# A change to a kernel

A Trainium2 kernel in raw Bass. Each change is traced through the code before it is run; then its result is given, and at the end why.

## The inputs

From the reference program:

~~~python
kernel_name = 'mk_decoder_preln_d2_seqx_r4_246d3b'
~~~

The reference program's inputs, by name, type and shape:

~~~text
x: float32 [4, 1024, 256]
ctx_1024: float32 [4, 77, 256]
fside_BxS2_0: float32 [4, 77]
mask_BxS2_bk0: bool [4, 77]
mask_BxS2_ff1: float32 [4, 77]
L0_attn_Wq: float32 [256, 256]
L0_attn_bq: float32 [256]
L0_attn_Wk: float32 [256, 256]
L0_attn_bk: float32 [256]
L0_attn_Wv: float32 [256, 256]
L0_attn_bv: float32 [256]
L0_attn_Wo: float32 [256, 256]
L0_attn_bo: float32 [256]
L0_attn_rel_W: float32 [3, 512]
L0_attn_rel_b: float32 [3]
L0_attn_logical_bias: float32 [16, 3]
L0_attn_gate_W: float32 [16, 256]
L0_attn_gate_b: float32 [16]
L0_xattn_Wq_w: float32 [256, 256]
L0_xattn_Wq_b: float32 [256]
L0_xattn_Wkv_w: float32 [512, 256]
L0_xattn_Wkv_b: float32 [512]
L0_xattn_out_w: float32 [256, 256]
L0_xattn_out_b: float32 [256]
L0_ffn_w_gate: float32 [1024, 256]
L0_ffn_w_up: float32 [1024, 256]
L0_ffn_w_down: float32 [256, 1024]
L1_attn_Wq: float32 [256, 1024]
L1_attn_Wk: float32 [256, 1024]
L1_attn_Wv: float32 [256, 1024]
L1_attn_Wb: float32 [256, 8]
L1_attn_Wa: float32 [256, 8]
L1_attn_A_log: float32 [8]
L1_attn_dt_bias: float32 [8]
L1_attn_Wg: float32 [256, 1024]
L1_attn_o_norm_w: float32 [128]
L1_attn_Wo: float32 [1024, 256]
L1_attn_W_fc: float32 [256, 1024]
L1_attn_W_proj: float32 [1024, 256]
L1_xattn_wq: float32 [256, 256]
L1_xattn_wk: float32 [256, 256]
L1_xattn_wv: float32 [256, 256]
L1_xattn_ln_gamma: float32 [256]
L1_xattn_ln_beta: float32 [256]
L1_xattn_dense_w: float32 [256, 256]
L1_xattn_dense_b: float32 [256]
L1_ffn_Wq: float32 [256, 256]
L1_ffn_Wk_c: float32 [256, 64]
L1_ffn_Wv_c: float32 [256, 64]
L1_ffn_Wk: float32 [64, 256]
L1_ffn_Wv: float32 [64, 256]
L1_ffn_Wo: float32 [256, 256]
L1_ffn_W_shared_in: float32 [256, 1024]
L1_ffn_W_shared_out: float32 [512, 256]
L1_ffn_W1_shared: float32 [256, 1024]
L1_ffn_W2_experts: float32 [8, 512, 256]
L1_ffn_Wg_gate: float32 [256, 2]
L1_ffn_We_gate: float32 [256, 8]
L1_ffn_group_bias: float32 [2]
L1_ffn_expert_bias: float32 [8]
L1_ffn_norm1_w: float32 [256]
L1_ffn_norm2_w: float32 [256]
~~~

## The kernel

This version passes the check below. Parts that the changes do not touch are left out, as marked.

~~~python
import numpy as np
from contextlib import ExitStack
import concourse.bass as bass
from concourse import mybir
F32 = mybir.dt.float32
BF16 = mybir.dt.bfloat16
ALU = mybir.AluOpType
ACT = mybir.ActivationFunctionType
AX = mybir.AxisListType
P = 128
B, S, D = 4, 1024, 256
T = B * S
TILES = T // P
TPB = S // P
KD = D // P
NH = 16
# ... lines 17 to 21 left out
    def __init__(self, eng, sem, per, turn=None):
        self.eng, self.sem, self.per, self.turn, self.n = eng, sem, per, turn, 0
# ... lines 24 to 36 left out
class Room:
# ... lines 38 to 41 left out
    def sb(self, name, shape, dt=F32):
        return self.ctx.enter_context(self.nc.sbuf_tensor(f"{self.stage}_{name}", shape, dt))
    def ps(self, name, shape, dt=F32):
        return self.ctx.enter_context(self.nc.psum_tensor(f"{self.stage}_{name}", shape, dt))
    def sem(self, name):
        self.sems.append(self.nc.alloc_semaphore(f"{self.stage}_{name}"))
        return self.sems[-1]
# ... lines 49 to 54 left out
def stage_pre0(nc, d):
    G = 4
# ... lines 57 to 60 left out
    NA = 4 + 3 * NH
    PAIRS = ((1, 0), (2, 0), (2, 1), (0, 1))
    with ExitStack() as ctx:
# ... lines 64 to 81 left out
        row = r.sb("row", [P, 4, D + NH + NA])
# ... lines 83 to 92 left out
        def need(eng, name, value):
            if value > 0:
                eng.wait_ge(m[name], value)
# ... lines 96 to 210 left out
            dve.tensor_scalar(bqs[:], bq[:], HD ** -0.5, None, ALU.mult).then_inc(m["consts"], 1)
# ... lines 212 to 220 left out
            dve.sem_inc(m["consts"], 1)
# ... lines 222 to 330 left out
def stage_attn0(nc, d):
# ... lines 332 to 341 left out
    with ExitStack() as ctx:
# ... lines 343 to 358 left out
        row = r.sb("row", [P, 2, D])
# ... lines 360 to 378 left out
        def need(eng, name, value):
            if not isinstance(value, int) or value > 0:
                eng.wait_ge(m[name], value)
# ... lines 382 to 486 left out
                link = Link(dve, m["chain"], 1, tile(v, z))
# ... lines 488 to 619 left out
def stage_mid0(nc, d):
# ... lines 621 to 624 left out
    with ExitStack() as ctx:
# ... lines 626 to 657 left out
        e = {n: [r.sem(f"{n}{z}") for z in range(4)] for n in ("in", "out")}
        block = ctx.enter_context(nc.Block())
        def need(eng, name, value):
            if value > 0:
                eng.wait_ge(m[name], value)
# ... lines 663 to 666 left out
        def _(sp):
# ... lines 668 to 702 left out
            for z in range(4):
                sp.wait_ge(e["out"][z], 16 * TILES // 4)
# ... lines 705 to 740 left out
        def _(dve):
# ... lines 742 to 746 left out
            dve.tensor_scalar(mskf[:], mskf[:], 1.0, 1e30, ALU.subtract, ALU.mult).then_inc(m["msk"], 1)
# ... lines 748 to 764 left out
            for tile in steps():
# ... lines 766 to 772 left out
                if t is not None:
                    dve.wait_ge(m["fb_done"], 2 * t + 2)
                    need(dve, "sub_done", t - 1)
                    dve.reduce_max(mx[:, t % 2], pr[:, t % 4], AX.X).then_inc(m["mx_done"], 1)
                t = tile(1)
                if t is not None:
                    dve.wait_ge(m["exp_done"], t + 1)
                    need(dve, "pr_done", t - 1)
                    dve.reduce_sum(sm[:, t % 2], pr[:, t % 4], AX.X).then_inc(m["sum_done"], 1)
# ... lines 782 to 805 left out
                if t is not None:
# ... lines 807 to 809 left out
                    dve.tensor_tensor(pr[:, t % 4, 0:12].rearrange("p (g h) k -> p g h k", g=2),
                                      sc[:, 0:2, 0:6 * SK].rearrange("p g (h k) -> p g h k", k=SK),
                                      bias.rearrange("p (o q) k -> p o q k", o=1).to_broadcast([P, 2, 6, SK]), ALU.add).then_inc(m["fb_done"], 1)
# ... lines 813 to 947 left out
def stage_ffn0(nc, d):
# ... lines 949 to 951 left out
    LAST = TILES + 6
    with ExitStack() as ctx:
# ... lines 954 to 972 left out
        m = {n: r.sem(n) for n in names.split()}
        e = {n: [r.sem(f"{n}{k}") for k in range(10 if n == "in" else 4)] for n in ("in", "out")}
# ... lines 975 to 977 left out
        def need(eng, name, value):
            if value > 0:
                eng.wait_ge(m[name], value)
# ... lines 981 to 984 left out
        def _(sp):
# ... lines 986 to 1003 left out
            for z in range(4):
                sp.wait_ge(e["out"][z], 16 * TILES // 4)
        @block.gpsimd
        def _(pool):
# ... lines 1008 to 1010 left out
            pool.memset(half[:], -0.5).then_inc(m["consts"], 1)
            pool.wait_ge(m["consts"], 1)
# ... lines 1013 to 1045 left out
        def _(dve):
            dve.wait_ge(m["consts"], 1)
# ... lines 1048 to 1062 left out
            for s, tile in steps():
                t = tile(4)
                if t is not None:
                    dve.wait_ge(m["h_done"], t + 1)
                    need(dve, "sh_done", t - 3)
                    dve.tensor_reduce(am[:, t % 4, 1:2], hh[:, t % 2], AX.X, ALU.max, apply_absolute_value=True).then_inc(m["hm_done"], 1)
# ... lines 1069 to 1079 left out
                if t is not None:
                    dve.wait_ge(m["xn_done"], t + 1)
                    need(dve, "sx_done", t - 3)
                    dve.tensor_reduce(am[:, t % 4, 0:1], xn[:, t % 2], AX.X, ALU.max, apply_absolute_value=True).then_inc(m["xm_done"], 1)
                    scales(t, 0, "xm_done", "xi_done", "xs_done")
                t = tile(3)
                if t is not None:
                    dve.wait_ge(m["sx_done"], t + 1)
                    dve.wait_ge(m["u_mm"], t + 1)
# ... lines 1089 to 1101 left out
        def _(act):
# ... lines 1103 to 1108 left out
            act.wait_ge(m["consts"], 1)
# ... lines 1110 to 1140 left out
        def _(pe):
            wg, wu = [two(wt[n][:]) for n in range(2)]
            wd = wt[2][:].rearrange("p (c n) -> p c n", c=KI)
            pe.wait_ge(m["consts"], 1)
# ... lines 1145 to 1148 left out
            for s, tile in steps():
                t = tile(3)
                if t is not None:
# ... lines 1152 to 1162 left out
                    ins.then_inc(m["u_mm"], 1)
# ... lines 1164 to 1190 left out
def stage_gdn_in(nc, d):
    NC = 3 * GD // 512
    with ExitStack() as ctx:
# ... lines 1194 to 1210 left out
        alr, gar, zero = r.sb("alr", [P, 2, P]), r.sb("gar", [P, 2, P]), r.sb("zero", [P, P])
# ... lines 1212 to 1216 left out
        m = {n: r.sem(n) for n in names.split()}
        steps = "in free va rstd sq va2 rstd2 xn xt_mm xt_c ab_mm ab_done qk_sq nq rq qkv_done out"
        e = {n: [r.sem(f"{n}{z}") for z in range(2)] for n in steps.split()}
        block = ctx.enter_context(nc.Block())
        PAIRS = TILES // 2
# ... lines 1222 to 1232 left out
        def _(sp):
            def load(p):
                for z in range(2):
                    hold(sp, r.passed, e["free"][z], p + 1)
                    sp.dma_start(x[:, z], d["x3"][bass.ds((p * 2 + z) * P, P), :]).then_inc(e["in"][z], 16)
# ... lines 1238 to 1244 left out
            for p, last in pairs(sp):
                if not last:
                    load(p + 1)
                for z in range(2):
# ... lines 1249 to 1251 left out
                    sp.dma_start(d["qkv"][bass.ds((p * 2 + z) * P, P), :], qkv[:, z]).then_inc(e["out"][z], 16)
# ... lines 1253 to 1259 left out
            for z in range(2):
                sp.wait_ge(e["out"][z], 16 * PAIRS)
        @block.gpsimd
        def _(pool):
            pool.memset(half[:], -0.5).then_inc(m["consts"], 1)
            pool.memset(zero[:], 0.0).then_inc(m["zeros"], 1)
            pool.wait_ge(m["consts"], 1)
# ... lines 1267 to 1281 left out
        def _(dve):
# ... lines 1283 to 1337 left out
            for p, last in pairs(dve):
# ... lines 1339 to 1341 left out
                for z in range(2):
                    dve.wait_ge(e["ab_mm"][z], p + 1)
                    dve.tensor_copy(ab[:, bass.ds(p * 2 + z, 1)].rearrange("p o c -> p (o c)"), pab[z][:]).then_inc(e["ab_done"][z], 1)
                    if last and z:
                        dve.wait_ge(e["ab_done"][0], PAIRS)
                        dve.wait_ge(e["ab_done"][1], PAIRS)
# ... lines 1348 to 1364 left out
            dve.wait_ge(m["zeros"], 1)
            for n in range(2):
                dve.tensor_tensor_scan(gar[:, n], alr[:, n], zero[:], 1.0, ALU.mult, ALU.add).then_inc(m["gar_done"], 1)
# ... lines 1368 to 1453 left out
def stage_gdn_core(nc, d):
    HG = 4
    NG = GH // HG
# ... lines 1457 to 1460 left out
    with ExitStack() as ctx:
# ... lines 1462 to 1474 left out
        tm, um, xm, x5 = [r.sb(n, [P, GH, W32]) for n in ("tm", "um", "xm", "x5")]
# ... lines 1476 to 1478 left out
        st, sd = r.sb("S", [P, GH, DK]), r.sb("Sd", [P, GH, DK])
# ... lines 1480 to 1486 left out
        m = {n: r.sem(n) for n in names.split()}
# ... lines 1488 to 1492 left out
        def need(eng, name, value):
            if not isinstance(value, int) or value > 0:
                eng.wait_ge(m[name], value)
# ... lines 1496 to 1560 left out
        def _(pool):
# ... lines 1562 to 1569 left out
            pool.memset(t64[:], 0.0).then_inc(m["consts"], 1)
# ... lines 1571 to 1622 left out
        def _(act):
# ... lines 1624 to 1626 left out
            for c, q, a, x in steps(act):
# ... lines 1628 to 1668 left out
                if c is not None:
                    output(1)
                    act.wait_ge(m["o_c"], c * NG + 2 * NG)
                    act.dma_start(d["o"][bass.ds(c * P, P), :], o[:, x % 2].rearrange("p h e -> p (h e)")).then_inc(m[f"out{x % 2}"], 16)
# ... lines 1673 to 1678 left out
            for z in range(2):
                act.wait_ge(m[f"out{z}"], 16 + 16 * TILES // 2)
        @block.vector
        def _(dve):
            dve.memset(st[:], 0.0).then_inc(m["s_done"], NG)
            for c, q, a, x in steps(dve):
                if x == -1:
                    dve.wait_ge(m["w_in"], 32)
                def residual(g):
# ... lines 1688 to 1690 left out
                    dve.tensor_tensor(rr[:, gs(g)], vv[:, x % 2, gs(g)], pk[g][:], ALU.subtract).then_inc(m["r_done"], 1)
# ... lines 1692 to 1771 left out
        def _(pe):
# ... lines 1773 to 1775 left out
            for c, q, a, x in steps(pe):
                if x == -1:
                    pe.wait_ge(m["consts"], 1)
# ... lines 1779 to 1872 left out
                def results(g):
                    need(pe, "dl_done", c * NG + g + 1)
                    for h in range(g * HG, g * HG + HG):
                        ins = pe.matmul(po[g][:, h % HG], att[:, 1 + x % 4, h], dl[:, h], start=False, stop=h % HG == HG - 1)
                    ins.then_inc(m["o_mm"], 1)
                    if x == TPB - 1:
                        pe.sem_inc(m["ds_done"], 1)
                        return
                    if g == 0:
                        need(pe, "kp_done", c + 1)
                    for h in range(g * HG, g * HG + HG):
                        ins = pe.matmul(pk[g][:, h % HG], kp[:, x % 4, h], dl[:, h], start=True, stop=True)
                    ins.then_inc(m["ds_done"], 1)
# ... lines 1886 to 1940 left out
def stage_gdn_out(nc, d):
    FF = 1024
    KF = FF // P
    PAIRS = TILES // 2
    with ExitStack() as ctx:
# ... lines 1946 to 1958 left out
        no, ro = r.sb("no", [P, 2, GH]), r.sb("ro", [P, 2, GH])
# ... lines 1960 to 1970 left out
        m = {n: r.sem(n) for n in names.split()}
        e = {n: [r.sem(f"{n}{k}") for k in range(3 if n == "x_in" else 2)] for n in ("x_in", "o_in", "out")}
        block = ctx.enter_context(nc.Block())
        both = lambda v: v.rearrange("p z n -> p (z n)")
        def need(eng, name, value):
            if value > 0:
                eng.wait_ge(m[name], value)
# ... lines 1978 to 1990 left out
        def _(sp):
# ... lines 1992 to 2022 left out
            for n in range(2):
                sp.wait_ge(e["out"][n], 16 * PAIRS // 2)
        @block.gpsimd
        def _(pool):
            pool.memset(eps[:, 0], 1e-5)
            pool.memset(eps[:, 1], 1e-6)
            pool.memset(half[:], -0.5).then_inc(m["consts"], 1)
            pool.wait_ge(m["consts"], 1)
            for pair in rounds():
# ... lines 2032 to 2054 left out
                if p is not None:
                    pool.wait_ge(m["nv_done"], p + 1)
                    need(pool, "on_done", 2 * p)
                    pool.tensor_tensor(both(ro[:]), both(no[:]), half[:], ALU.pow).then_inc(m["ro_done"], 1)
        @block.vector
        def _(dve):
            dve.wait_ge(m["consts"], 1)
            for pair in rounds():
# ... lines 2063 to 2117 left out
                if p is not None:
                    need(dve, "ro_done", p)
                    for z in range(2):
                        dve.wait_ge(m["sq_done"], 2 * p + z + 1)
                        dve.reduce_sum(no[:, z], sq[:, z].rearrange("p (h e) -> p h e", e=DK), AX.X).then_inc(m["no_done"], 1)
# ... lines 2123 to 2190 left out
        def _(pe):
# ... lines 2192 to 2228 left out
            def project(p, z):
# ... lines 2230 to 2232 left out
                pe.wait_ge(m["xm_done"], 2 * min(p + 1, PAIRS - 1) + z + 1)
# ... lines 2234 to 2274 left out
def stage_lin(nc, d):
    SK = 77
    NKV = D + NH
    TURN = 13
    LAST = TILES + TURN + 4
    with ExitStack() as ctx:
# ... lines 2281 to 2286 left out
        same = r.sb("same", [P, KD, NKV])
# ... lines 2288 to 2304 left out
        py = [r.ps(f"py{n}", [P, 512]) for n in range(2)]
# ... lines 2306 to 2308 left out
        m = {n: r.sem(n) for n in names.split()}
        e = {n: [r.sem(f"{n}{k}") for k in range(6 if n == "xr_in" else 4)] for n in ("x_in", "a_in", "xr_in", "att_out", "z_out", "src_out")}
        block = ctx.enter_context(nc.Block())
        def need(eng, name, value):
            if value > 0:
                eng.wait_ge(m[name], value)
# ... lines 2315 to 2320 left out
        def _(sp):
# ... lines 2322 to 2340 left out
            for s, tile in steps():
# ... lines 2342 to 2345 left out
                if j is not None:
# ... lines 2347 to 2350 left out
                    sp.dma_start(a[:, j % 4], rows[j * P:(j + 1) * P, :]).then_inc(e["a_in"][j % 4], 16)
# ... lines 2352 to 2360 left out
                if j is not None:
                    sp.wait_ge(m["z_done"], j + 1)
                    sp.dma_start(d["x5"][j * P:(j + 1) * P, :], z_[:, j % 4]).then_inc(e["z_out"][j % 4], 16)
# ... lines 2364 to 2367 left out
            for n in range(4):
                sp.wait_ge(e["z_out"][n], 16 * TILES // 4)
                sp.wait_ge(e["src_out"][n], 16 * TILES // 4)
        @block.gpsimd
        def _(pool):
# ... lines 2373 to 2378 left out
            pool.memset(half[:], -0.5).then_inc(m["consts"], 1)
            pool.wait_ge(m["consts"], 1)
# ... lines 2381 to 2409 left out
        def _(dve):
            dve.wait_ge(m["consts"], 1)
# ... lines 2412 to 2565 left out
        def _(pe):
# ... lines 2567 to 2594 left out
            pe.wait_ge(m["consts"], 1)
            for s, tile in steps():
# ... lines 2597 to 2626 left out
                if j is not None:
                    pe.wait_ge(e["a_in"][j % 4], 16 * (j // 4) + 16)
# ... lines 2629 to 2641 left out
def stage_pre1(nc, d):
    G = 4
# ... lines 2644 to 2648 left out
    with ExitStack() as ctx:
# ... lines 2650 to 2662 left out
        row = r.sb("row", [P, 2, G, D])
# ... lines 2664 to 2669 left out
        m = {n: r.sem(n) for n in names.split()}
        block = ctx.enter_context(nc.Block())
        def need(eng, name, value):
            if value > 0:
                eng.wait_ge(m[name], value)
# ... lines 2675 to 2723 left out
        def _(dve):
# ... lines 2725 to 2732 left out
            def rest(k):
# ... lines 2734 to 2736 left out
                dve.tensor_tensor(qr[:, k % 4], qf[:, k % 4], parts[:, k % 4, 0], ALU.subtract).then_inc(m["qr_done"], 1)
            def last(k):
                dve.wait_ge(m["p1_done"], k + 1)
                dve.wait_ge(m["qr_done"], k + 1)
                dve.tensor_tensor(parts[:, k % 4, 2], qr[:, k % 4], parts[:, k % 4, 1], ALU.subtract).then_inc(m["p2_done"], 1)
# ... lines 2742 to 2750 left out
        def _(act):
# ... lines 2752 to 2762 left out
            def row_copy(i, s):
# ... lines 2764 to 2766 left out
                act.activation(row[:, i % 2, s], rowp[:], ACT.Copy).then_inc(m["row_done"], 1)
# ... lines 2768 to 2843 left out
def stage_attn1(nc, d):
# ... lines 2845 to 2847 left out
    QT = W // P
    GC = GR * HD
# ... lines 2850 to 2855 left out
    with ExitStack() as ctx:
# ... lines 2857 to 2869 left out
        row = r.sb("row", [P, 2, QT, GC])
# ... lines 2871 to 2875 left out
        m = {n: r.sem(n) for n in names.split()}
# ... lines 2877 to 2929 left out
        def _(sp):
            def load_v(v, w):
                sp.dma_start(vs[:], d["v1"][bass.ds((v * 2 + w // 2) * S, S), :].rearrange("(n p) c -> p n c", p=P)).then_inc(m["vs_in"], 16)
            def negated_maxima(v, w):
                it = v * BODY + w
                pause(sp, "nt_done", it + 1)
                sp.dma_start(d["mx1"][bass.ds(it * 3, 3)].rearrange("a s i -> s a i"), nt[:]).then_inc(m["nt_out"], 16)
# ... lines 2937 to 2939 left out
            def store(v, w):
# ... lines 2941 to 2943 left out
                sp.dma_start(d["at1"][bass.ds(u * S + (w % 2) * W, W), :].rearrange("(t p) c -> p t c", p=P),
                             row[:, w % 2]).then_inc(m[f"out{w % 2}"], 16)
# ... lines 2946 to 2969 left out
        def _(pool):
# ... lines 2971 to 2977 left out
            def split(it):
# ... lines 2979 to 2982 left out
                pool.tensor_tensor(nr[:], nf[:], nt[:, 0], ALU.subtract).then_inc(m["nr_done"], 1)
# ... lines 2984 to 2986 left out
                pool.tensor_tensor(nt[:, 2], nr[:], nt[:, 1], ALU.subtract).then_inc(m["nt_done"], 1)
# ... lines 2988 to 2998 left out
        def _(dve):
            def row_maxima(v, w, n):
                for j in range(4 * n, 4 * n + 4):
                    number = (v * BODY + w) * 4 * NB + j
                    pause(dve, "max_mm", number + 1)
                    dve.reduce_max(mx[w % 2][:].rearrange("p h t a -> p (h t a)")[:, j:j + 1], bank(("row", number))[:], AX.X).then_inc(m["max_done"], 1)
            def negate(v, w):
                pause(dve, "max_done", (v * BODY + w + 1) * 4 * NB)
                dve.tensor_reduce(nm[:].rearrange("p (h t) -> p h t", h=GR), mx[w % 2][:], AX.X, ALU.max, negate=True).then_inc(m["nm_done"], 1)
# ... lines 3008 to 3011 left out
            def normalise(v, w):
# ... lines 3013 to 3016 left out
                dve.reciprocal(rs[:], o[:, :, :, HD:HD + 1]).then_inc(m["chain"], 1)
                pause(dve, "chain", it + 1)
                pause(dve, f"out{w % 2}", (v * 2 + w // 2) * 16)
                dve.tensor_tensor(row[:, w % 2].rearrange("p t (h e) -> p t h e", e=HD), o[:, :, :, 0:HD],
                                  rs[:].to_broadcast([P, QT, GR, HD]), ALU.mult).then_inc(m["row_done"], 1)
# ... lines 3022 to 3128 left out
def stage_moe(nc, d):
    HID = 512
    KH = HID // P
    NG, NE = 2, 8
    NL = NG + NE
    TOPK = 2
    BIG = 1e30
    ROUND = 12582912.0
    PAIRS = TILES // 2
    HALF = PAIRS // 2
    HT = TILES // 2
    ZERO_ROWS = NE * REGION
    SL = SLOTS
    with ExitStack() as ctx:
# ... lines 3143 to 3152 left out
        off, slot_no, slot_row = r.sb("off", [P, 2, 2, NE]), r.sb("slot_no", [P, SL]), r.sb("slot_row", [P, 2, SL])
        half = r.sb("half", [P, 2])
        zero = r.sb("zero", [P, HID])
# ... lines 3156 to 3158 left out
        acc = r.sb("acc", [P, TILES, D])
        junk = r.sb("junk", [P, 2, D])
        ssq, va, rs = [r.sb(n, [P, 2, 2]) for n in ("ssq", "va", "rs")]
        ssq2, va2, rs2 = [r.sb(n, [P, 2, 2]) for n in ("ssq2", "va2", "rs2")]
        sil, hidt, hid = r.sb("sil", [P, 2, HID]), r.sb("hidt", [P, 2, KH, 2 * P]), r.sb("hid", [P, 4, HID])
        lg, gm, em, dif, ex = r.sb("lg", [P, 2, NL]), r.sb("gm", [P, 2, 1]), r.sb("em", [P, 2, 1]), r.sb("dif", [P, 2, NL]), r.sb("ex", [P, 2, NL])
        ing, sm, pe_ = r.sb("ing", [P, 2, NE]), r.sb("sm", [P, 2, 2]), r.sb("pe", [P, 2, NE])
# ... lines 3166 to 3174 stand in the diff
        padf = r.sb("padf", [P, NE])
# ... lines 3176 to 3182 stand in the diff
        few = r.ps("few", [P, 64])
# ... lines 3184 to 3193 stand in the diff
        def need(eng, name, value):
            if value > 0:
                eng.wait_ge(m[name], value)
        def steps():
            yield None, 0
            for i in range(PAIRS):
                yield i, i + 1 if i + 1 < PAIRS else None
        def tail(s):
            n = s - SL - 4
            c, k = n // 4, n % 4
            return (c, k) if 0 <= c < HALF else None
        @block.sync
        def _(sp):
            def load_pair(p):
# ... lines 3208 to 3211 left out
                for z in range(2):
                    sp.dma_start(a[:, p % 2, z].rearrange("p (h c) -> p h c", h=4), d["at1"].rearrange("(u s) c -> u s c", s=S)
                                 [b * 4:b * 4 + 4, (ih * 2 + z) * P:(ih * 2 + z + 1) * P, :].rearrange("h p c -> p h c")).then_inc(e["a_in"][p % 2], 16)
                    sp.dma_start(src[:, p % 2, z], d["src1"][(p * 2 + z) * P:(p * 2 + z + 1) * P, :]).then_inc(e["a_in"][p % 2], 16)
            def pad(h):
                sp.wait_ge(m["table_done"], h + 1)
# ... lines 3218 to 3238 stand in the diff
            sp.dma_start(ident[:], d["ident"]).then_inc(m["id_in"], 16)
            load_pair(0)
            sp.dma_start(wo[:], rows_in(d["L1_ffn_Wo"])).then_inc(m["wo_in"], 16)
            sp.dma_start(n1[:], d["L1_ffn_norm1_w"].partition_broadcast(P)).then_inc(m["n1_in"], 16)
# ... lines 3243 to 3249 left out
            sp.dma_start(wso[:], rows_in(d["L1_ffn_W_shared_out"])).then_inc(m["wso_in"], 16)
            sp.dma_start(earlier[:], d["before"].partition_broadcast(P)).then_inc(m["const_in"], 16)
            sp.dma_start(upto[:], d["moe_upto"].partition_broadcast(P)).then_inc(m["const_in"], 16)
            sp.dma_start(upper[:], d["moe_upper"]).then_inc(m["const_in"], 16)
# ... lines 3254 to 3262 stand in the diff
            for i, nxt in steps():
                if nxt is not None and nxt + 1 < PAIRS and nxt >= 1:
                    load_pair(nxt + 1)
                if i == HALF + 1:
                    pad(0)
            for s in range(3):
                load_rows(s)
            for s in range(LAST):
                if s == 2:
# ... lines 3272 to 3284 stand in the diff
        def _(pool):
            pool.memset(ones[:], 1.0)
            pool.memset(zero[:], 0.0)
            pool.memset(half[:], -0.5).then_inc(m["consts"], 1)
            pool.wait_ge(m["consts"], 1)
# ... lines 3290 to 3293 left out
            def scatter(p):
                pool.wait_ge(m["pos_done"], p + 1)
                for z in range(2):
                    t = 2 * p + z
                    pool.wait_ge(m["mul_done"], 4 * p + 3 + z)
# ... lines 3299 to 3311 stand in the diff
                pool.tensor_tensor(rs2[:, c % 2], va2[:, c % 2], half[:], ALU.pow).then_inc(m["rs2_done"], 1)
            for i, nxt in steps():
                if nxt is not None:
# ... lines 3315 to 3329 stand in the diff
            wide = lambda v, n: v.to_broadcast([P, 2, n])
            flat = lambda v: v.rearrange("p z n -> p (z n)")
            def product(n):
                i, q = n // 4, n % 4
                dve.wait_ge(m["sil_done"], n + 1)
                if q < 2:
                    need(dve, "so_mm", i - 1)
                    out = hidt[:, i % 2, 2 * q:2 * q + 2].rearrange("p c n -> p (c n)")
                else:
                    t = 2 * i + q - 2
                    if t >= 4:
                        dve.wait_ge(e["sc_out"][t % 4], 32 * (t // 4))
                    out = hid[:, t % 4]
                dve.tensor_tensor(out, sil[:, n % 2], ub[n % 2][:], ALU.mult).then_inc(m["mul_done"], 1)
            def first_sum(p):
                dve.wait_ge(e["a_in"][p % 2], 64 * (p // 2) + 64)
# ... lines 3346 to 3360 left out
            def logits_in(p):
# ... lines 3362 to 3374 left out
                dve.tensor_tensor(dif[:, :, NG:], lg[:, :, NG:], wide(em[:], NE), ALU.subtract).then_inc(m["dif_done"], 1)
            def ranks(p):
# ... lines 3377 to 3396 left out
                if p == HALF:
                    dve.wait_ge(m["cn_mm"], 1)
# ... lines 3399 to 3408 left out
            def chosen(p, out, values):
                for k in range(TOPK):
                    ins = dve.tensor_tensor(pick[:, :, k], sel[:, 2 * p:2 * p + 2, k], values, ALU.mult)
# ... lines 3412 to 3418 stand in the diff
                dve.tensor_copy(idx[:, 2 * p:2 * p + 2], posf[:, 2 * p:2 * p + 2]).then_inc(m["pos_done"], 1)
            def first_acc(p):
                dve.wait_ge(m["so_mm"], p + 1)
                dve.tensor_tensor(acc[:, 2 * p:2 * p + 2].rearrange("p t n -> p (t n)"), flat(x[:, p % 2]), so[:], ALU.add).then_inc(m["acc0"], 1)
            def tables(h):
                dve.wait_ge(m["cn_mm"], h + 1)
                dve.tensor_copy(cnt[:], cn).then_inc(m["cnt_done"], 1)
                dve.wait_ge(m["cnt_done"], h + 1)
                link(dve.tensor_scalar(num[:], cnt[:], 1.0 / P, (P - 1) / (2.0 * P), ALU.mult, ALU.add))
# ... lines 3428 to 3430 left out
                link(dve.reduce_sum(cumi[:], sq8[:], AX.X))
                link(dve.tensor_tensor(ge[:], slot_no[:].rearrange("p (s o) -> p s o", o=1).to_broadcast([P, SL, NE]),
                                       cumi[:].rearrange("p (o f) -> p o f", o=1).to_broadcast([P, SL, NE]), ALU.is_ge))
                dve.tensor_tensor(gn[:], ge[:], num[:].rearrange("p (o f) -> p o f", o=1).to_broadcast([P, SL, NE]), ALU.mult)
                link(dve.reduce_sum(ei[:], ge[:], AX.X))
                link(dve.reduce_sum(first[:], gn[:], AX.X))
                dve.tensor_scalar(rowf[:, 0], ei[:], float(NE - 1), None, ALU.min)
                link(dve.scalar_tensor_tensor(rowf[:, 3], first[:], -float(P), slot_row[:, h], ALU.mult, ALU.add))
                link(dve.scalar_tensor_tensor(rowf[:, 2], ei[:], float(REGION), rowf[:, 3], ALU.mult, ALU.add))
                dve.tensor_scalar(rowf[:, 1], rowf[:, 2], float(h * SORTED + ZERO_ROWS), None, ALU.min)
# ... lines 3441 to 3470 stand in the diff
                dve.tensor_scalar(va2[:, c % 2], ssq2[:, c % 2], 1.0 / D, 1e-6, ALU.mult, ALU.add).then_inc(m["var2_done"], 1)
            def last_norm(c):
                dve.wait_ge(m["rs2_done"], c + 1)
# ... lines 3474 to 3482 left out
                dve.tensor_tensor(flat(y[:, c % 2]), flat(y[:, c % 2]), flat(x5[:, c % 2]), ALU.add).then_inc(m["out_done"], 1)
# ... lines 3484 to 3521 left out
        def _(act):
            def gate(n):
                act.wait_ge(m["u_mm"], n + 1)
                need(act, "mul_done", n - 1)
                act.activation(sil[:, n % 2], ua[n % 2][:], ACT.Silu).then_inc(m["sil_done"], 1)
# ... lines 3527 to 3543 left out
            def copy_rows(s):
                act.wait_ge(m["tb_mm"], s + 1)
                need(act, "ob_mm", s - 1)
                act.activation(rt[:, s % 2].rearrange("p k n -> p (k n)"), ua[s % 2][:], ACT.Copy).then_inc(m["rt_c"], 1)
# ... lines 3548 to 3554 stand in the diff
                act.dma_start(d["x6"][c * 2 * P:(c + 1) * 2 * P, :].rearrange("(z p) c -> p z c", p=P), y[:, c % 2]).then_inc(e["out"][c % 2], 16)
            for i, nxt in steps():
                if nxt is not None:
# ... lines 3558 to 3584 left out
        def _(pe):
            def turn_a(p):
                pe.wait_ge(e["a_in"][p % 2], 64 * (p // 2) + 64)
# ... lines 3588 to 3607 left out
            def logits(p):
# ... lines 3609 to 3612 left out
                if p == HALF:
                    pe.wait_ge(m["cnt_done"], 1)
# ... lines 3615 to 3618 left out
            def inner(n):
# ... lines 3620 to 3623 left out
                for side, bank in enumerate((ua[n % 2], ub[n % 2])):
                    if q < 2:
                        for c in range(2):
                            at_ = side * HID + (2 * q + c) * P
# ... lines 3628 to 3633 left out
                ins.then_inc(m["u_mm"], 1)
# ... lines 3635 to 3638 left out
            def counts(h):
                pe.wait_ge(m["pos_done"], (h + 1) * HALF)
                pe.matmul(cn, ones[:], cum[:, 2], start=True, stop=True).then_inc(m["cn_mm"], 1)
            def shared_out(p):
                pe.wait_ge(m["mul_done"], 4 * p + 2)
                if p == 0:
                    pe.wait_ge(m["wso_in"], 16)
                need(pe, "acc0", p)
                for z in range(2):
                    for k in range(KH):
# ... lines 3649 to 3655 stand in the diff
                    pe.wait_ge(m["rt_c"], s - 1)
                for k in range(KH):
                    ins = pe.transpose(ua[s % 2][:, k * P:(k + 1) * P], rows[:, s % 4, k * P:(k + 1) * P], ident[:])
                ins.then_inc(m["tb_mm"], 1)
            def expert(s):
                if s == 0:
                    pe.wait_ge(m["w2_in"], 16 * NE)
                if s % SL == 0:
                    pe.wait_ge(m["table_done"], s // SL + 1)
# ... lines 3665 to 3670 left out
                ins.then_inc(m["ob_mm"], 1)
            pe.wait_ge(m["id_in"], 16)
            pe.wait_ge(m["consts"], 1)
# ... lines 3674 to 3698 left out
SLOTS = T // 128 + 7
REGION = T // 2 + P
SORTED = 8 * REGION + SLOTS * P
SCRATCH = {
    "q3": ((3, D, T), BF16), "k3": ((3, D, T), BF16), "v0": ((T, D), F32), "aux": ((T, 4 + 3 * NH), F32),
    "ljd": ((3, T), F32), "attn": ((T, D), F32),
    "x1": ((T, D), F32), "x2": ((T, D), F32), "x3": ((T, D), F32), "x4": ((T, D), F32), "x5": ((T, D), F32),
    "qkv": ((T, 3 * GD), F32), "be": ((P, TILES * GH), F32), "o": ((T, GD), F32),
    "alr": ((TILES * GH, P), F32), "gar": ((TILES * GH, P), F32),
# ... lines 3708 to 3714 stand in the diff
    a = {k: np.asarray(v) for k, v in inputs.items()}
    out = {"ident": np.eye(P, dtype=np.float32)}
    out["head_mask"] = np.repeat(np.eye(NH // 2, dtype=np.float32), HD, axis=0)
    t, u = np.arange(P)[:, None], np.arange(P)[None, :]
    below = lambda n: ((t // n) % 2 == 1) & (u // n == t // n - 1)
    eye = np.eye(P, dtype=np.float32)
    fold = lambda v: v.reshape(4, 32, 4, 32)[np.arange(4), :, np.arange(4)].reshape(P, 32)
    out["eye32"] = fold(eye)
    out["levels32"] = np.stack([fold(eye - below(2 ** n)) for n in range(5)], axis=1).astype(np.float32)
    out["ctx"] = a["ctx_1024"].reshape(-1, D)
    out["mask_ff_cols"] = a["mask_BxS2_ff1"].T
    heads = np.repeat(np.eye(NH, dtype=np.float32), HD, axis=1)
    same = np.concatenate([heads.T @ heads > 0, heads.T > 0], axis=1).astype(np.float32)
    out["same_head"] = same.reshape(KD, P, -1).transpose(1, 0, 2)
    out["before"] = np.tril(np.ones((8, 8), np.float32), -1)
    out["moe_upto"] = np.tril(np.ones((8, 8), np.float32))
# ... lines 3731 to 3736 stand in the diff
    ang = (np.arange(S, dtype=np.float32)[None, :] * freq[:, None]).astype(np.float64)
    out["rope_cos"] = np.tile(np.repeat(np.cos(ang), 2, axis=0), (P // HD, 1)).astype(np.float32)
    out["rope_sin"] = np.tile(np.stack([-np.sin(ang), np.sin(ang)], axis=1).reshape(HD, S), (P // HD, 1)).astype(np.float32)
    for name in ("L1_ffn_Wq", "L1_ffn_Wk"):
        out[name + "_swapped"] = a[name].reshape(-1, D // 2, 2)[:, :, ::-1].reshape(-1, D)
    out["mask_words"] = np.repeat(a["mask_BxS2_bk0"].view(np.uint8), 4, axis=1).view(np.int32)
    out["x"] = a["x"].reshape(T, D)
# ... lines 3744 to 3757 left out
def kernel(**inputs):
# ... lines 3759 to 3769 left out
    results = run_bass_kernel_spmd(nc, [arrays], core_ids=[0]).results[0]
    return results["s_x6"].reshape(B, S, D)
~~~

## The check

Each version is built for the chip and then run in the instruction-level simulator with its race detector on. The run must end, and the outputs must be finite and agree with the reference within bounds. A version can fail by a data race, a semaphore race, a deadlock, NaN or inf, wrong values, a read of memory that it has not written, or a refusal by the build. The simulator fills memory that was never written with NaN and refuses most reads of bytes that still belong to an earlier tile.

## Change 1, to the kernel above

~~~diff
--- before.py
+++ after.py
@@ -3166,9 +3166,9 @@
         gt, eq, rank = r.sb("gt", [P, 2, NE, NE]), r.sb("eq", [P, 2, NE, NE]), r.sb("rank", [P, 2, NE])
         sel, mine, cum = r.sb("sel", [P, TILES, TOPK, NE]), r.sb("mine", [P, 2, NE]), r.sb("cum", [P, 3, NE])
         pick, posn, posf = r.sb("pick", [P, 2, TOPK, NE]), r.sb("posn", [P, 2, NE]), r.sb("posf", [P, TILES, TOPK])
-        fe, shift, moved = r.sb("fe", [P, NE]), r.sb("shift", [P, HT * TOPK, NE]), r.sb("moved", [P, HT * TOPK])
-        idx, gidx = [r.sb(n, [P, TILES, TOPK], mybir.dt.uint32) for n in ("idx", "gidx")]
-        wsel = r.sb("wsel", [P, TILES, TOPK])
+        idx = r.sb("idx", [P, TILES, TOPK], mybir.dt.uint32)
+        tag, spare, tags = r.sb("tag", [P, TILES, TOPK, 2]), r.sb("spare", [P, 2, NE + 1, 2]), r.sb("tags", [P, 4, 2])
+        home = r.sb("home", [P, 3, 1], mybir.dt.uint32)
         cnt, num, cumi = r.sb("cnt", [P, NE]), r.sb("num", [P, NE]), r.sb("cumi", [P, NE])
         sq8, ge, gn = r.sb("sq8", [P, NE, NE]), r.sb("ge", [P, SL, NE]), r.sb("gn", [P, SL, NE])
         ei, first, rowf = r.sb("ei", [P, SL]), r.sb("first", [P, SL]), r.sb("rowf", [P, 4, SL])
@@ -3176,7 +3176,7 @@
         table = r.sb("table", [P, 2, 2, SL], mybir.dt.int32)
         pads = r.sb("pads", [P, 2, NE], mybir.dt.int32)
         rows, rt, yb = r.sb("rows", [P, 4, HID]), r.sb("rt", [P, 2, KH, P]), r.sb("yb", [P, 3, D])
-        g, x5, y = r.sb("g", [P, 4, TOPK, D]), r.sb("x5", [P, 2, 2, D]), r.sb("y", [P, 2, 2, D])
+        g, x5, y = r.sb("g", [P, 2, TOPK, 2, D]), r.sb("x5", [P, 2, 2, D]), r.sb("y", [P, 2, 2, D])
         ua, ub = [[r.ps(f"{n}{k}", [P, HID]) for k in range(2)] for n in ("ua", "ub")]
         turned = r.ps("turned", [P, 2, KD, P])
         wop, so = r.ps("wop", [P, 2 * D]), r.ps("so", [P, 2 * D])
@@ -3184,10 +3184,10 @@
         lp, pf, cn = few[:, 0:2 * NL], few[:, 2 * NL:2 * NL + 2 * NE], few[:, 2 * NL + 2 * NE:2 * NL + 3 * NE]
         names = ("id_in wo_in wi0_in wi1_in wso_in wl_in n1_in n2_in const_in w2_in consts "
                  "at_mm at_c wo_mm xs_done sq_done var_done rs_done x_done xt_mm xt_c l_mm dif_done ex_done m_done pf_mm pos_done "
-                 "u_mm sil_done mul_done so_mm acc0 cn_mm cnt_done table_done gidx_done pad_out zero_out chain "
+                 "tag_in u_mm sil_done mul_done so_mm acc0 cn_mm cnt_done table_done pad_out zero_out home_done chain "
                  "tb_mm rt_c ob_mm y_copy acc1 acc2 sq2_done var2_done rs2_done yn_done out_done")
         m = {n: r.sem(n) for n in names.split()}
-        e = {n: [r.sem(f"{n}{k}") for k in range(c)] for n, c in (("a_in", 2), ("sc_out", 4), ("row_in", 4), ("y_out", 3), ("g_in", 4),
+        e = {n: [r.sem(f"{n}{k}") for k in range(c)] for n, c in (("a_in", 2), ("sc_out", 4), ("tag_out", 2), ("row_in", 4), ("y_out", 3), ("g_in", 2),
                                                                  ("x5_in", 2), ("out", 2))}
         block = ctx.enter_context(nc.Block())
         LAST = 2 * SL
@@ -3218,21 +3218,31 @@
                 for n in range(NE):
                     row = sp.value_load(pads[0:1, h, n:n + 1], min_val=0, max_val=2 * SORTED - P)
                     sp.dma_start(d["hid_s"][bass.ds(row, P), :], zero[:]).then_inc(m["pad_out"], 16)
+                    sp.dma_start(d["tag_s"][bass.ds(row, P), :], spare[:, h, n]).then_inc(m["pad_out"], 16)
             def load_rows(s):
                 h = s // SL
                 if s % SL == 0:
                     for n in range(4):
                         sp.wait_ge(e["sc_out"][n], 32 * HT * (h + 1) // 4)
-                    sp.wait_ge(m["pad_out"], 16 * NE * (h + 1))
+                    for n in range(2):
+                        sp.wait_ge(e["tag_out"][n], 32 * HT * (h + 1) // 2)
+                    sp.wait_ge(m["pad_out"], 32 * NE * (h + 1))
                     if h == 0:
-                        sp.wait_ge(m["zero_out"], 32)
+                        sp.wait_ge(m["zero_out"], 64)
                 need(sp, "tb_mm", s - 3)
                 row = sp.value_load(table[0:1, h, 1, s % SL:s % SL + 1], min_val=0, max_val=2 * SORTED - P)
                 sp.dma_start(rows[:, s % 4], d["hid_s"][bass.ds(row, P), :]).then_inc(e["row_in"][s % 4], 16)
-            def store_rows(s):
-                h, at_ = s // SL, s % SL * P
-                sp.wait_ge(m["y_copy"], s + 1)
-                sp.dma_start(d[f"y_s{h}"][at_:at_ + P, :], yb[:, s % 3]).then_inc(e["y_out"][s % 3], 16)
+                need(sp, "y_copy", s - 3)
+                sp.dma_start(tags[:, s % 4], d["tag_s"][bass.ds(row, P), :]).then_inc(e["row_in"][s % 4], 16)
+            def load_results(c):
+                h = c // HALF
+                if c % HALF == 0:
+                    for n in range(3):
+                        sp.wait_ge(e["y_out"][n], 16 * (h + 1) * SL // 3)
+                need(sp, "acc2", c - 1)
+                for k in range(TOPK):
+                    at_ = k * T + c * 2 * P
+                    sp.dma_start(g[:, c % 2, k], d["y_t"][at_:at_ + 2 * P, :].rearrange("(z p) c -> p z c", p=P)).then_inc(e["g_in"][c % 2], 16)
             def load_x5(c):
                 need(sp, "out_done", c - 1)
                 sp.dma_start(x5[:, c % 2], d["x5"][c * 2 * P:(c + 1) * 2 * P, :].rearrange("(z p) c -> p z c", p=P)).then_inc(e["x5_in"][c % 2], 16)
@@ -3254,9 +3264,14 @@
             sp.dma_start(off[:], d["moe_off"].partition_broadcast(P)).then_inc(m["const_in"], 16)
             sp.dma_start(slot_no[:], d["moe_slot"].partition_broadcast(P)).then_inc(m["const_in"], 16)
             sp.dma_start(slot_row[:], d["moe_slot_row"].partition_broadcast(P)).then_inc(m["const_in"], 16)
+            sp.dma_start(tag[:], d["moe_tag"]).then_inc(m["tag_in"], 16)
+            sp.dma_start(spare[:], d["moe_spare"]).then_inc(m["tag_in"], 16)
+            sp.wait_ge(m["tag_in"], 32)
+            sp.wait_ge(m["consts"], 1)
             for h in range(2):
-                sp.wait_ge(m["consts"], 1)
-                sp.dma_start(d["hid_s"][h * SORTED + ZERO_ROWS:h * SORTED + ZERO_ROWS + P, :], zero[:]).then_inc(m["zero_out"], 16)
+                at_ = h * SORTED + ZERO_ROWS
+                sp.dma_start(d["hid_s"][at_:at_ + P, :], zero[:]).then_inc(m["zero_out"], 16)
+                sp.dma_start(d["tag_s"][at_:at_ + P, :], spare[:, h, NE]).then_inc(m["zero_out"], 16)
             for n in range(NE):
                 sp.dma_start(w2[:, :, n], rows_in(d["L1_ffn_W2_experts"][n])).then_inc(m["w2_in"], 16)
             sp.dma_start(n2[:], d["L1_ffn_norm2_w"].partition_broadcast(P)).then_inc(m["n2_in"], 16)
@@ -3272,13 +3287,15 @@
                     pad(1)
                 if s + 3 < LAST:
                     load_rows(s + 3)
-                if s >= 1:
-                    store_rows(s - 1)
                 if tail(s) and tail(s)[1] == 0:
+                    load_results(tail(s)[0])
                     load_x5(tail(s)[0])
-            store_rows(LAST - 1)
+            for c in range(HALF, HALF + 2):
+                load_x5(c)
             for c in range(HALF, PAIRS):
-                load_x5(c)
+                load_results(c)
+                if c >= HALF + 2:
+                    load_x5(c)
             for n in range(2):
                 sp.wait_ge(e["out"][n], 16 * PAIRS // 2)
         @block.gpsimd
@@ -3299,13 +3316,12 @@
                     for k in range(TOPK):
                         pool.indirect_dma_start(d["hid_s"], bass.IndirectOffsetOnAxis(idx[:, t, k:k + 1], 0), hid[:, t % 4], None
                                                 ).then_inc(e["sc_out"][t % 4], 16)
-            def gather(c):
-                for z in range(2):
-                    t = 2 * c + z
-                    need(pool, "acc2", t - 3)
-                    for k in range(TOPK):
-                        pool.indirect_dma_start(g[:, t % 4, k], None, d[f"y_s{c // HALF}"], bass.IndirectOffsetOnAxis(gidx[:, t, k:k + 1], 0)
-                                                ).then_inc(e["g_in"][t % 4], 16)
+                        pool.indirect_dma_start(d["tag_s"], bass.IndirectOffsetOnAxis(idx[:, t, k:k + 1], 0), tag[:, t, k], None
+                                                ).then_inc(e["tag_out"][t % 2], 16)
+            def results(s):
+                pool.wait_ge(m["home_done"], s + 1)
+                pool.wait_ge(m["y_copy"], s + 1)
+                pool.indirect_dma_start(d["y_t"], bass.IndirectOffsetOnAxis(home[:, s % 3], 0), yb[:, s % 3], None).then_inc(e["y_out"][s % 3], 16)
             def last_root(c):
                 pool.wait_ge(m["var2_done"], c + 1)
                 need(pool, "yn_done", 2 * (c - 1))
@@ -3315,15 +3331,12 @@
                     root(nxt)
                 if i is not None:
                     scatter(i)
-            for h in range(2):
-                for n in range(3):
-                    pool.wait_ge(e["y_out"][n], 16 * (h + 1) * SL // 3)
-                pool.wait_ge(m["gidx_done"], h + 1)
-                for c in range(h * HALF, h * HALF + HALF):
-                    gather(c)
-                    if c > h * HALF:
-                        last_root(c - 1)
-                last_root(h * HALF + HALF - 1)
+            for s in range(LAST):
+                results(s)
+                if tail(s) and tail(s)[1] == 2:
+                    last_root(tail(s)[0])
+            for c in range(HALF, PAIRS):
+                last_root(c)
         @block.vector
         def _(dve):
             link = Link(dve, m["chain"], 0)
@@ -3412,7 +3425,9 @@
                 link(ins)
                 return dve.reduce_sum(out, pick[:], AX.X)
             def places(p):
-                link(chosen(p, wsel[:, 2 * p:2 * p + 2], pe_[:]))
+                if p == 0:
+                    dve.wait_ge(m["tag_in"], 32)
+                link(chosen(p, tag[:, 2 * p:2 * p + 2, :, 1], pe_[:]))
                 dve.wait_ge(m["pf_mm"], p + 1)
                 link(dve.tensor_tensor(posn[:], pf.rearrange("p (z n) -> p z n", z=2), off[:, p // HALF], ALU.add))
                 link(chosen(p, posf[:, 2 * p:2 * p + 2], posn[:]))
@@ -3441,30 +3456,21 @@
                 link(dve.tensor_tensor(padf[:], cnt[:], off[:, h, 0], ALU.add))
                 dve.tensor_copy(pads[:, h], padf[:])
                 dve.tensor_copy(table[:, h], rowf[:, 0:2]).then_inc(m["table_done"], 1)
-                here = lambda v: v[:, h * HT:(h + 1) * HT].rearrange("p t k -> p (t k)")
-                link(dve.tensor_tensor(fe[:], cumi[:], num[:], ALU.subtract))
-                link(dve.scalar_tensor_tensor(fe[:], fe[:], float(P), off[:, h, 0], ALU.mult, ALU.subtract))
-                link(dve.tensor_tensor(shift[:], sel[:, h * HT:(h + 1) * HT].rearrange("p t k n -> p (t k) n"),
-                                       fe[:].rearrange("p (o n) -> p o n", o=1).to_broadcast([P, HT * TOPK, NE]), ALU.mult))
-                link(dve.reduce_sum(moved[:], shift[:], AX.X))
-                link(dve.tensor_tensor(moved[:], moved[:], here(posf), ALU.add))
-                dve.tensor_copy(here(gidx), moved[:]).then_inc(m["gidx_done"], 1)
             def copy_out(s):
-                dve.wait_ge(m["ob_mm"], s + 1)
+                dve.wait_ge(e["row_in"][s % 4], 32 * (s // 4) + 32)
                 if s >= 3:
                     dve.wait_ge(e["y_out"][s % 3], 16 * (s // 3))
-                dve.tensor_copy(yb[:, s % 3], ub[s % 2][:, 0:D]).then_inc(m["y_copy"], 1)
+                dve.tensor_copy(home[:, s % 3], tags[:, s % 4, 0:1]).then_inc(m["home_done"], 1)
+                dve.wait_ge(m["ob_mm"], s + 1)
+                dve.tensor_scalar(yb[:, s % 3], ub[s % 2][:, 0:D], tags[:, s % 4, 1:2], None, ALU.mult).then_inc(m["y_copy"], 1)
             def gathered(c):
                 if c == 0:
                     dve.wait_ge(m["acc0"], PAIRS)
-                for k, name in enumerate(("acc1", "acc2")):
-                    for z in range(2):
-                        t = 2 * c + z
-                        if k == 0:
-                            dve.wait_ge(e["g_in"][t % 4], 32 * (t // 4) + 32)
-                        else:
-                            dve.wait_ge(m["acc1"], t + 1)
-                        dve.scalar_tensor_tensor(acc[:, t], g[:, t % 4, k], wsel[:, t, k:k + 1], acc[:, t], ALU.mult, ALU.add).then_inc(m[name], 1)
+                dve.wait_ge(e["g_in"][c % 2], 32 * (c // 2) + 32)
+                both = acc[:, 2 * c:2 * c + 2]
+                dve.tensor_tensor(both, both, g[:, c % 2, 0], ALU.add).then_inc(m["acc1"], 1)
+                dve.wait_ge(m["acc1"], c + 1)
+                dve.tensor_tensor(both, both, g[:, c % 2, 1], ALU.add).then_inc(m["acc2"], 1)
             def last_variance(c):
                 dve.wait_ge(m["sq2_done"], 2 * c + 2)
                 need(dve, "rs2_done", c - 1)
@@ -3548,7 +3554,7 @@
             def last_squares(c):
                 need(act, "var2_done", c - 1)
                 for z in range(2):
-                    act.wait_ge(m["acc2"], 2 * c + z + 1)
+                    act.wait_ge(m["acc2"], c + 1)
                     act.activation(junk[:, z], acc[:, 2 * c + z], ACT.Square, accum_out=ssq2[:, c % 2, z:z + 1]).then_inc(m["sq2_done"], 1)
             def store(c):
                 act.wait_ge(m["out_done"], c + 1)
@@ -3649,7 +3655,7 @@
                         ins = pe.matmul(so[:, z * D:(z + 1) * D], hidt[:, p % 2, k, z * P:(z + 1) * P], wso[:, k], start=k == 0, stop=k == KH - 1)
                 ins.then_inc(m["so_mm"], 1)
             def turn_rows(s):
-                pe.wait_ge(e["row_in"][s % 4], 16 * (s // 4) + 16)
+                pe.wait_ge(e["row_in"][s % 4], 32 * (s // 4) + 32)
                 if s < 2:
                     pe.wait_ge(m["mul_done"], 4 * PAIRS)
                 else:
@@ -3708,7 +3714,7 @@
     "src1": ((T, D), F32), "q1": ((3, B * D, S), BF16), "k1": ((3, B * D, S), BF16), "v1": ((4 * T, D // 4), F32),
     "mx1": ((3 * 2 * NH, 16, P), BF16), "at1": ((4 * T, D // 4), F32),
     "latt": ((B * NH, S, HD), F32),
-    "hid_s": ((2 * SORTED, 512), F32), "y_s0": ((SLOTS * P, D), F32), "y_s1": ((SLOTS * P, D), F32),
+    "hid_s": ((2 * SORTED, 512), F32), "tag_s": ((2 * SORTED, 2), F32), "y_t": ((2 * T + 18 * P, D), F32),
     "x6": ((T, D), F32),
 }
 def layout(inputs):
@@ -3731,6 +3737,12 @@
     out["moe_upper"] = np.triu(np.ones((P, P), np.float32), 1)
     region = np.arange(2)[:, None] * SORTED + np.arange(8)[None, :] * REGION
     out["moe_off"] = np.repeat(region[:, None], 2, axis=1).astype(np.float32)
+    tag = np.zeros((P, TILES, 2, 2), np.float32)
+    tag[..., 0] = np.arange(P)[:, None, None] + P * np.arange(TILES)[None, :, None] + T * np.arange(2)[None, None, :]
+    out["moe_tag"] = tag
+    spare = np.zeros((P, 2, 9, 2), np.float32)
+    spare[..., 0] = 2 * T + np.arange(P)[:, None, None] + P * np.arange(18).reshape(1, 2, 9)
+    out["moe_spare"] = spare
     out["moe_slot"] = np.arange(SLOTS, dtype=np.float32)
     out["moe_slot_row"] = (np.arange(2)[:, None] * SORTED + np.arange(SLOTS)[None, :] * P).astype(np.float32)
     freq = 1.0 / np.float32(10000.0) ** (np.arange(0, HD, 2, dtype=np.float32) / np.float32(HD))
~~~

### Trace

1. The diff in order:
   - Buffers: `fe`, `shift`, `moved`, `gidx` and `wsel` go. `tag`, `spare`, `tags` and `home` come, and `g` is reshaped.
   - Semaphores: `gidx_done` goes. `tag_in`, `home_done` and `tag_out` (2) come, and `g_in` has 2.
   - SP: `pad` also writes `tag_s`. `load_rows` waits `tag_out` and loads `tags`. `store_rows` goes and `load_results` comes. The constants and tail are reordered.
   - Pool: `scatter` adds a tag scatter, `results(s)` scatters `yb` into `y_t`, and `gather` goes.
   - DVE: `places` writes `tag[..., 1]`, `tables` loses its gather indices, and `copy_out` and `gathered` are rewritten.
   - ACT: `acc2` is counted per pair. PE: `row_in` is counted in 32s.
   - Scratch and layout: `tag_s`, `y_t`, `moe_tag`, `moe_spare`.

2. Sizes. T = 4096, TILES = 32, PAIRS = 16, HALF = 8, HT = 16, SL = 39, LAST = 78, REGION = 2176, SORTED = 22400, ZERO_ROWS = 17408. The largest home row is 8192 + 127 + 128·17 = 10495, and `y_t` has 8192 + 2304 = 10496 rows. Bounds hold. Every value is exact in fp32.

3. Who writes `tag`, `spare` and `tags`? Both constants arrive under `tag_in` = 32. SP waits for it before storing `spare`, and DVE waits at `p == 0` before writing column 1. The `link` chain and `pos_done` follow that write before Pool reads `tag[:, t, k]`. `tags` is loaded under `row_in`, now two DMAs per slot. For s = 0 both PE and DVE wait 32; for s = 77 (slot 1) both wait 32·19 + 32 = 640, and slot 1 has loads 1, 5, ..., 77, which is 20·32 = 640. Counts agree.

4. Reuse of `tags`. Load s = 4 needs `y_copy` ≥ 1, so copy 0 has finished reading slot 0. Two loads on one `row_in` semaphore are never from different rounds: load 4 follows `tb_mm` ≥ 1 and `y_copy` ≥ 1, and both follow the full 32. Closed.

5. `home` and `yb` have three slots. `copy_out(3)` waits `y_out[0]` ≥ 16 before either write, so scatter 0 has finished reading both. Pool's scatter waits `home_done` and `y_copy`. The multiply takes PSUM `ub` and an SBUF [P, 1] scalar on DVE, writing SBUF, which is legal.

6. `y_out` waits in `load_results`. For c = 0 SP waits 16·39/3 = 208 on each. Could scatter 39 help to meet 208 on `y_out[0]`? `copy_out(39)` itself waits 16·13 = 208 before scatter 39 can be issued, so the value is exact. For c = 8 the wait is 416, which is the total. Clean.

7. `g` and `acc`. `load_results(c)` needs `acc2` ≥ c - 1, so the pair c - 2 was consumed. Each pair adds 32 on `g_in[c % 2]`; c = 15 waits 32·7 + 32 = 256, which is eight rounds. `acc1` is waited before the second add, and ACT waits `acc2` ≥ c + 1. At the SP tail, `load_x5(9)` needs `out_done` ≥ 8, which needs only pairs 0 to 7. No cycle shows in the printed lines.

8. `pad_out`: 8 experts × 2 DMAs × 16 = 256 per half against `32 * NE * (h + 1)`. `pad(1)` is issued at s == 2, after SP's own wait for 256, so nothing mixes. `zero_out`: four DMAs give 64, waited as 64.

9. `tag_out`. Each tile issues two tag scatters on `tag_out[t % 2]`. A half has eight tiles per semaphore, so 8·32 = 256, and `32 * HT * (h + 1) // 2` = 256 at h = 0. The number is right. Can other increments meet this wait? The old `sc_out[t % 4]` is gated: `product` has `if t >= 4: dve.wait_ge(e["sc_out"][t % 4], 32 * (t // 4))`, so tile 16 is scattered only after `sc_out[0]` reaches 128, with one tile in flight per semaphore.

10. The same question for `tag_out[0]`, which gets tiles 0, 2, ..., 14, then 16. Tile 16's scatter waits `pos_done` and `mul_done`. Behind `mul_done` stands the wait on `sc_out[0]`, the hidden rows of tile 12. No printed line waits for tile 14's tag scatter before tile 16's is issued. Only SP waits on `tag_out`, once per half. Issue order on Pool's queue does not help: the Trainium skill's "DMA: Bandwidth & Descriptors" says two DMAs through one engine are not ordered, and that two in-flight DMAs sharing a semaphore can fill each other's count.

11. Is SP's wait already past when tile 16 increments? No. SP reaches `load_rows(0)` only after the whole `steps()` loop, whose last `load_pair(15)` comes late in the second half. Pool does not wait for SP's `tag_out` wait, so increments of tiles 16 to 30 are unordered with `wait_ge(tag_out[0], 256)`. The value 256 can be met with part of tile 14 missing and part of tile 16 present. `tag_out[1]` is counted the same way, with tiles 15 and 17. The wait does not identify its increments.

12. Home rows of unused slots. In `tables`, a slot beyond the used ones gets `rowf[:, 1]` clamped to h·SORTED + 17408, so every unused slot loads the same `spare[:, h, NE]` tags. Its scatter goes to the same 128 rows of `y_t`. A half has 4096 assignments, so 32 to 39 slots are used and commonly several remain. Scatters 37 and 38 would use different `y_out` semaphores, and only s - 3 is waited for. Two unordered writes to the same DRAM bytes are possible. The data is zero times weight 0 and nobody reads it, so the numbers are unharmed. This is a second hazard, dependent on the routing.

13. Reads of `y_t` for c < 8 cover rows below 2048 and 4096 to 6143. Second-half scatters hit rows 2048 to 4095, 6144 to 8191 and spares. Disjoint.

14. Weighing. Counts, operands and bounds hold. The half-way `tag_out` wait lacks the per-slot gate that `sc_out` has; it is there for any routing and comes before any `y_t` scatter. The duplicate spare rows come later and depend on unused slots. The forecast is a semaphore race on `tag_out`, with a DRAM write race on `y_t` as the alternative. Some doubt remains over how strictly scatters on one Pool queue are judged.

Verdict before the run: it fails with a semaphore race (chance of passing: 24 in 100).

### Result

The version failed with a data race.

~~~text
RaceCondition: Single-core race (core 0)
WRITE(s_y_t) without proper synchronization with prior op WRITE(s_y_t) that updates moe_y_out1 to 208, but this WRITE only waited on moe_y_out1 >= 192 since its last clear or decrement (128 increments before that are not counted). Both are SDMA packets (numbered per (queue, engine) ring, over the whole run, in the order their producers registered them): prior is packet #165 on SWDGE queue 0 (qPoolDynamic) engine 0; current is packet #166 on SWDGE queue 0 (qPoolDynamic) engine 0: same ring (engine 0), but no packet from #165 up to (not including) #166 carries DMB or WB, and a bit on the later p [cut]
Prior Instruction I-58453 :  PL DMACopy out=[dt.float32@s_y_t_set:[[256, 10496], [1, 256]]] in=[dt.float32@moe_yb_set+256:[[768, 128], [1, 256]], dt.uint32@moe_home_set+1:[[3, 128], [1, 1]], R[Pool_last_index_58451]] queue=qPoolDynamic mode=Copy oob_is_err=True cce_op=AluOpType.bypass single_packet=False ant_dge_precooked=False  update:S[moe_y_out1]+=16
Current Instruction I-58458 :  PL DMACopy out=[dt.float32@s_y_t_set:[[256, 10496], [1, 256]]] in=[dt.float32@moe_yb_set+512:[[768, 128], [1, 256]], dt.uint32@moe_home_set+2:[[3, 128], [1, 1]], R[Pool_last_index_58456]] queue=qPoolDynamic mode=Copy oob_is_err=True cce_op=AluOpType.bypass single_packet=False ant_dge_precooked=False  update:S[moe_y_out2]+=16
~~~

## Trying a fix

Step 12: in the cut message, prior `moe_y_out1` to 208 is scatter 37, current `moe_y_out2` scatter 38, both to shared spare rows; 192 covers only 34. Slots from 32 may be unused, so each after 32 must wait for its predecessor. Steps 9-11's `tag_out` slip is mended too.

~~~diff
--- before.py
+++ after.py
@@ -3310,4 +3310,7 @@
                 pool.tensor_tensor(rs[:, p % 2], va[:, p % 2], half[:], ALU.pow).then_inc(m["rs_done"], 1)
             def scatter(p):
+                if p == HALF:
+                    for n in range(2):
+                        pool.wait_ge(e["tag_out"][n], 32 * HT // 2)
                 pool.wait_ge(m["pos_done"], p + 1)
                 for z in range(2):
@@ -3320,4 +3323,6 @@
                                                 ).then_inc(e["tag_out"][t % 2], 16)
             def results(s):
+                if s % SL > T // P:
+                    pool.wait_ge(e["y_out"][(s - 1) % 3], 16 * ((s - 1) // 3) + 16)
                 pool.wait_ge(m["home_done"], s + 1)
                 pool.wait_ge(m["y_copy"], s + 1)
~~~

Scatter 38 now waits for `y_out[1]` at 208, and the chain from slot 32 orders all shared spare writes of a half. Pool's waits for 256 put tile 16's `tag_out` increments after those SP counts. Both waits need only DMAs already issued, so they add no cycle and no bytes. The run had stopped before the combining tail, where a deadlock or another race could still show through left-out lines; passing is likelier than not. Chance of passing: 77 in 100.

The patched version passed the check.

The run confirms that the race on `y_t` is gone and no other shows; the patched version was not run on a chip. The patch cures the fault, giving up overlap between scatters from slot 33 on, used slots included. "Steps 9-11's `tag_out` slip is mended too" is false: neither `tag_out[0]` nor `tag_out[1]` had one, and the hunk holds Pool at `p == HALF`.

## Why change 1 failed

The deciding rule comes from the message and the Trainium skill's "DMA: Bandwidth & Descriptors": a later DMA's write is not ordered after an earlier DMA's write, even on one ring; the issuing engine has to be ordered after the first DMA's completion, as by a wait on its completion semaphore, before it issues the second. Before the change `store_rows` wrote from `at_ = s % SL * P`, so each slot of a half had rows of its own and needed no such wait. Both racing writes are zero rows times weight 0, and `load_results` reads only rows below 8192.

On a chip. Only the checker objects to this; by the code and the pages no harm to the result on a chip follows (not run).

The trace in hindsight. Step 12 had the pair exactly, but step 14 ranked it below `tag_out` as depending on the routing. That harmless data never clears a write race was not weighed. Seven slots are surplus over 32, so two unused ones are likely.

Steps 10 and 11 took the shared `tag_out` count as a fault. SP first waits `sc_out[3]` ≥ 128, exact because tile 19's `product` waits for the same 128. Tile 15's hidden scatters are issued after tile 14's tags, and the skill page says that all 16 SWDGE engines post a strongly ordered increment. So tile 14's tags have landed, and the claim for `tag_out[0]` is false. For `tag_out[1]`, tile 15's last tag scatter follows those hidden scatters, so that argument does not reach it. The failing run reports nothing there, although SP's half-way waits and all tag scatters came before its report at scatter 38, so the check finds no fault in `tag_out[1]` either.

To carry over. When stores to fixed, distinct rows become scatters through an index table, check whether unused or padded slots share a destination. Two unordered DMA writes to the same bytes fail the check even if both write zeros that nobody reads.
